# A change to a kernel

A Trainium2 kernel in raw Bass. Each change is traced through the code before it is run; then its result is given, and at the end why.

## The inputs

The reference program's inputs, by name, type and shape:

~~~text
x: float32 [4, 256, 128]
ctx_1024: float32 [4, 256, 128]
mask_BxSxS2_ik0: int32 [4, 256, 256]
L0_xattn_w_q: float32 [128, 128]
L0_xattn_w_k: float32 [128, 128]
L0_xattn_w_v: float32 [128, 128]
L0_xattn_w_o: float32 [128, 128]
L0_xattn_b_o: float32 [128]
L0_ffn_gate_w: float32 [32, 128]
L0_ffn_gate_bias: float32 [32]
L0_ffn_expert_gate: float32 [32, 64, 128]
L0_ffn_expert_up: float32 [32, 64, 128]
L0_ffn_expert_down: float32 [32, 128, 64]
L0_ffn_shared_gate: float32 [128, 128]
L0_ffn_shared_up: float32 [128, 128]
L0_ffn_shared_down: float32 [128, 128]
~~~

## The kernel

This version passes the check below. Parts that the changes do not touch are left out, as marked.

~~~python
from contextlib import ExitStack
import numpy as np
import concourse.bass as bass
from concourse import mybir
F32 = mybir.dt.float32
F32R = mybir.dt.float32r
BF16 = mybir.dt.bfloat16
I32 = mybir.dt.int32
ALU = mybir.AluOpType
ACT = mybir.ActivationFunctionType
AX = mybir.AxisListType
P = 128
B, S, D = 4, 256, 128
H, DK = 16, 8
T = B * S
NC = T // P
QC = S // P
PAIRS = H // 2
PARTS = 3
BLOCKS = 6
STACK = BLOCKS * DK
STACKM = STACK + PARTS
HALFP = P // 2
VW = 32
VSLOT = VW // 2
E, I = 32, 64
NG, GE = 4, 8
TOPK = 8
FF = E * I + 2 * I
NI = FF // P
HALF = T // 2
HC = HALF // P
MASKED = -float(2**30)
QSCALE = float(1.0 / np.sqrt(np.float32(DK)))
EPS = 1e-5
ROUTED_SCALING = 2.5
FILL = -3.0e38
TAKEN = 3.0e38
PART_RING = 4
WB_RING = 3
LAG = 3
PIECES = 4
AHEAD = 12
KSPANS = [(0, S), (S, S), (2 * S, 2 * S)]
QSPANS = [(b * S, S) for b in range(B)]
def build(nc, x, ctxT, wqT, wkT, wvT, woT, bo, maskq, maskT, gwT, gbias, wgT, wuT, wdT,
          ident, identb, ones, qk_dram, m_dram, w_dram, outT):
    with ExitStack() as ctx:
        def sb(name, shape, dt):
            return ctx.enter_context(nc.sbuf_tensor(name, shape, dt))
        def sb_twice(first, then):
            with ExitStack() as early:
                before = [early.enter_context(nc.sbuf_tensor(*t)) for t in first]
            return before, [sb(*t) for t in then]
        def psum(name, shape, dt=F32):
            return ctx.enter_context(nc.psum_tensor(name, shape, dt))
        def sem(name):
            return ctx.enter_context(nc.semaphore(name))
# ... lines 59 to 63 left out
        idb_sb = sb("idb_sb", [P, P], BF16)
        m_sb = sb("m_sb", [P, 2, B, QC, S], I32)
        mq_sb, mt_sb = m_sb[:, 0], m_sb[:, 1]
        biasq = sb("biasq", [P, B, QC, S], BF16)
# ... lines 68 to 77 left out
        xnT = sb("xnT", [P, T], F32)
        stack = sb("stack", [P, PAIRS, 2, T], BF16)
        vs = sb("vs", [P, NC, H, VW], F32)
        def vs_of(u):
            return vs[:, :, :, :].rearrange("p c (g u j) w -> p (c g) u j w", u=2, j=4)[:, :, u]
        sums = sb("sums", [P, 2, QC, S], F32)
        top = sb("top", [P, B, QC, H], F32)
        top_rest = sb("top_rest", [P, QC, H], F32)
        ntop = sb("ntop", [P, QC, PARTS, H], BF16)
        ntopT = sb("ntopT", [PARTS * H, 2, S], BF16)
        (prob,), (gate, gu, hid, hidh, hidl) = sb_twice(
            [("prob", [P, 4, 2, QC, S], F32)],
            [("gate", [P, 3, HALF], F32), ("gu", [P, 2, HALF], F32), ("hid", [P, 3, HALF], F32),
             ("hidh", [P, PART_RING, HALF], F32R), ("hidl", [P, PART_RING, HALF], F32R)])
        (ctxT_sb, qp, kp, rest_q, rest_k, wq_sb, wk_sb, wv_sb), (wdh, wdl, eneg, wfin) = sb_twice(
# ... lines 93 to 138 left out
        t_ps = psum("t_ps", [P, 2, 512])
        o_ps = psum("o_ps", [P, 512])
        m_ps = psum("m_ps", [P, 512])
        m_psb = m_ps[:, :].bitcast(BF16)
# ... lines 143 to 145 left out
        d_mq = [sem(f"loaded_maskq{b}") for b in range(B)]
        d_mt = [sem(f"loaded_maskT{b}") for b in range(B)]
        d_gw, d_gb, d_wg, d_wu, d_wd, d_ones = (sem(f"loaded_{n}") for n in ("gw", "gb", "wg", "wu", "wd", "ones"))
        q_out = [sem(f"q_parts_in_dram{b}") for b in range(B)]
        k_out = [sem(f"k_parts_in_dram{i}") for i in range(len(KSPANS))]
        stack_in = [sem(f"stacks_loaded{b}") for b in range(B)]
        m_out = [sem(f"maxima_in_dram{b}") for b in range(B)]
        m_in = [sem(f"maxima_loaded{b}") for b in range(B)]
        pool_set = sem("pool_set")
        bo_added = sem("bo_added")
        biasq_ready = sem("biasq_ready")
        biast_ready = sem("biast_ready")
        var_ready = sem("var_ready")
        rstd_ready = sem("rstd_ready")
# ... lines 160 to 162 left out
        k_ps, q_ps = sem("k_ps"), sem("q_ps")
        k_high, q_high = sem("k_high"), sem("q_high")
        k_rest, q_rest = sem("k_rest"), sem("q_rest")
        k_low, q_low = sem("k_low"), sem("q_low")
        v_ps = sem("v_ps")
        v_ready = sem("v_ready")
        dve_step = sem("dve_step")
        s_ready = sem("s_ready")
        top_ready = sem("top_ready")
        ntop_ready = sem("ntop_ready")
        ntopT_ready = sem("ntopT_ready")
# ... lines 174 to 177 left out
        m_written = sem("m_written")
        m_read = sem("m_read")
# ... lines 180 to 196 left out
        gu_ready = sem("gu_ready")
        hid_ready, hidh_ready, hidl_ready = sem("hid_ready"), sem("hidh_ready"), sem("hidl_ready")
        wd_split = sem("wd_split")
        down_done = sem("down_done")
        yT_ready = sem("yT_ready")
        stored = sem("stored")
        uses = [("xnT", 0), ("xnT", 1), ("ntop", 0), ("xnT", 2), ("xnT", 3)]
        for b in range(B):
            if b == B - 1:
                uses += [("eneg", 0)]
            if b >= 1:
                uses += [("o", b - 1, 1), ("on", b - 1), ("proj", b - 1)]
            if b + 1 < B:
                uses += [("ntop", b + 1)]
            uses += [("o", b, 0)]
            if b == B - 1:
                uses += [("wT", 0)]
            if b >= 1:
                uses += [("xn2T", b - 1), ("logit", b - 1)]
        uses += [("o", B - 1, 1), ("on", B - 1), ("proj", B - 1), ("xn2T", B - 1), ("logit", B - 1),
                 ("eneg", 1), ("wT", 1)]
        def use(*key):
            return uses.index(tuple(key))
        pair_col = [(b, p) for b in range(B) for p in range(PAIRS)]
        NP = len(pair_col)
        def chunk_of(k):
            f, i = divmod(k, NI)
            c = (i - f) % NI
            return f, c, (f * (NI - 1) + c if c < NI - 1 else None)
        LAST = NP - AHEAD
        def t_bank(n, j):
            place = (n - LAST) % 3 if n >= LAST else 2
            return t_ps[:, j, :] if place == 2 else s_ps[:, 2 * place + j, :]
        def gu_bank(r, k):
            return s_ps[:, 2 * r + k % 3, :] if k % 3 < 2 else t_ps[:, r, :]
        step_of = {chunk_of(k)[2]: k for k in range(2 * NI)}
        def span_of(b):
            return min(b, len(KSPANS) - 1)
        def k_place(i):
            return t_ps[:, 0, 0:KSPANS[i][1]]
        def q_place(b):
            return t_ps[:, 1, 0:S] if b < B - 1 else o_ps[:, 0:S]
        block = ctx.enter_context(nc.Block())
        @block.sync
        def _(sp):
            xv = x.rearrange("(c p) d -> p c d", p=P)
            sp.dma_start(x_sb[:, 0:QC, :], xv[:, 0:QC, :]).then_inc(d_x, 16)
            sp.dma_start(mq_sb[:, 0, :, :], maskq[0].rearrange("(c p) k -> p c k", p=P)).then_inc(d_mq[0], 16)
# ... lines 245 to 248 left out
            sp.dma_start(x_sb[:, QC:NC, :], xv[:, QC:NC, :]).then_inc(d_xrest, 16)
            def to_dram(which, parts, span, part, count, block, times, out):
                t0, n = span
                src = parts[:, part:part + count, t0:t0 + n]
                if times > 1:
                    src = src.broadcast_to([P, times, n])
                sp.dma_start(qk_dram[block:block + count * times, :, which, t0:t0 + n].rearrange("c r t -> r c t"),
                             src).then_inc(out, 16)
            def k_to_dram(i):
                sp.wait_ge(k_low, i + 1)
                for block, count in ((0, 3), (3, 2), (5, 1)):
                    to_dram(1, kp, KSPANS[i], 0, count, block, 1, k_out[i])
            def q_to_dram(i):
                sp.wait_ge(q_high, 2 * i + 1)
                to_dram(0, qp, QSPANS[i], 0, 1, 0, 3, q_out[i])
                sp.wait_ge(q_high, 2 * i + 2)
                to_dram(0, qp, QSPANS[i], 1, 1, 3, 2, q_out[i])
                sp.wait_ge(q_low, i + 1)
                to_dram(0, qp, QSPANS[i], 2, 1, 5, 1, q_out[i])
            def stacks_back(b):
                t0, n = QSPANS[b]
                sp.wait_ge(k_out[span_of(b)], 48)
                sp.wait_ge(q_out[b], 48)
                src = qk_dram.rearrange("c (d j p) w t -> j (c d) (p w) t", d=DK, j=2)
                for j in range(2):
                    sp.dma_start(stack[HALFP * j:HALFP * j + STACK, :, :, t0:t0 + n].rearrange("r p w t -> r (p w) t"),
                                 src[j, :, :, t0:t0 + n]).then_inc(stack_in[b], 16)
            sp.dma_start(wv_sb[:, :], wvT).then_inc(d_wv, 16)
            sp.dma_start(idb_sb[:, :], identb).then_inc(d_idb, 16)
            k_to_dram(0)
            sp.dma_start(ctxT_sb[:, S:T], ctxT[:, S:T]).then_inc(d_ctxrest, 16)
            sp.dma_start(mq_sb[:, 1, :, :], maskq[1].rearrange("(c p) k -> p c k", p=P)).then_inc(d_mq[1], 16)
            q_to_dram(0)
            stacks_back(0)
            k_to_dram(1)
            q_to_dram(1)
            stacks_back(1)
            for b in range(B):
                sp.wait_ge(ntopT_ready, b + 1)
                sp.dma_start(m_dram[b], ntopT[:, b % 2, :]).then_inc(m_out[b], 16)
                sp.wait_ge(m_out[b], 16)
                src = m_dram[b].rearrange("(c p j) t -> j c p t", c=PARTS, j=2)
                for j in range(2):
                    sp.dma_start(stack[HALFP * j + STACK:HALFP * j + STACKM, :, 0, b * S:(b + 1) * S],
                                 src[j]).then_inc(m_in[b], 16)
                if b == 0:
                    k_to_dram(2)
                    for late in range(2, B):
                        q_to_dram(late)
                        stacks_back(late)
            def store(f):
                sp.wait_ge(yT_ready, f + 1)
                sp.dma_start(outT[:, f * HALF:(f + 1) * HALF], yT[:, f * HALF:(f + 1) * HALF]).then_inc(stored, 16)
# ... lines 302 to 319 left out
        def _(pool):
            nc.gpsimd.memset(minus_half[:, :], -0.5).then_inc(pool_set, 1)
            pool.wait_ge(pool_set, 1)
            for n, (a, e) in enumerate(((0, QC), (QC, NC))):
                pool.wait_ge(var_ready, n + 1)
# ... lines 325 to 334 left out
            for b in range(2, B):
                pool.wait_ge(d_mq[b], 16)
                nc.gpsimd.tensor_scalar(biasq[:, b, :, :], mq_sb[:, b, :, :], 0.0, MASKED,
                                        ALU.is_equal, ALU.mult).then_inc(biasq_ready, 1)
            pool.dma_start(w_sb[:, :], wgT).then_inc(d_wg, 16)
            for b in range(B):
                pool.wait_ge(d_mt[b], 16)
                nc.gpsimd.tensor_scalar(biast[:, b, :, :], mt_sb[:, b, :, :], 0.0, MASKED,
                                        ALU.is_equal, ALU.mult).then_inc(biast_ready, 1)
            pool.dma_start(bo_sb[:, :], bo.partition_broadcast(P)).then_inc(d_bo, 16)
            pool.dma_start(wo_sb[:, :], woT).then_inc(d_wo, 16)
            pool.dma_start(gw_sb[:, :], gwT).then_inc(d_gw, 16)
            pool.dma_start(gb_sb[:, :], gbias.partition_broadcast(P)).then_inc(d_gb, 16)
            pool.wait_ge(d_bo, 16)
            pool.wait_ge(xn_ready, NC)
            for c in range(NC):
                last = nc.gpsimd.tensor_tensor(xb_sb[:, c, :], x_sb[:, c, :], bo_sb[:, :], ALU.add)
            last.then_inc(bo_added, 1)
            pool.wait_ge(d_gw, 16)
            nc.gpsimd.tensor_copy(gwh[:, :], gw_sb[:, :]).then_inc(gw_split, 1)
            pool.wait_ge(gw_split, 1)
            nc.gpsimd.tensor_tensor(gwl[:, :], gw_sb[:, :], gwh[:, :].bitcast(F32), ALU.subtract).then_inc(gw_split, 1)
            def rstd2_step(b):
                pool.wait_ge(var2_ready, b + 1)
                cs = slice(QC * b, QC * b + QC)
                nc.gpsimd.tensor_tensor(rstd2[:, cs], vareps2[:, cs], minus_half[:, cs], ALU.pow).then_inc(rstd2_ready, 1)
            for r, (hi, lo) in enumerate(((wgh, wgl), (wuh, wul))):
                pool.wait_ge(w_rounded, PIECES * (r + 1))
                nc.gpsimd.tensor_tensor(lo[:, :], w_sb[:, :], hi[:, :].bitcast(F32), ALU.subtract).then_inc(w_split, 1)
                if r == 0:
                    pool.wait_ge(m_in[1], 32)
                    pool.wait_ge(w_split, 1)
                    pool.dma_start(w_sb[:, :], wuT).then_inc(d_wu, 16)
                    pool.wait_ge(biasq_ready, B)
                    pool.wait_ge(biast_ready, B)
                    pool.dma_start(wd_sb[:, :, :], wdT.rearrange("(c p) d -> p c d", p=P)).then_inc(d_wd, 16)
                    rstd2_step(0)
            rstd2_step(1)
            pool.wait_ge(wd_split, PIECES)
            nc.gpsimd.tensor_tensor(wdl[:, :, :], wd_sb[:, :, :], wdh[:, :, :].bitcast(F32),
                                    ALU.subtract).then_inc(wd_split, 1)
            rstd2_step(2)
            for k in range(2 * NI):
                if k == 5:
                    rstd2_step(3)
                pool.wait_ge(hidh_ready, k + 1)
                nc.gpsimd.tensor_tensor(hidl[:, k % PART_RING, :], hid[:, k % 3, :],
                                        hidh[:, k % PART_RING, :].bitcast(F32), ALU.subtract).then_inc(hidl_ready, 1)
        @block.tensor
        def _(pe):
            def m_use(*key):
                n = use(*key)
                if n:
                    pe.wait_ge(m_read, n)
            def k_proj(i):
                t0, n = KSPANS[i]
                if i:
                    pe.wait_ge(d_ctxrest, 16)
                    pe.wait_ge(k_rest, i)
                nc.tensor.matmul(k_place(i), wk_sb[:, :], ctxT_sb[:, t0:t0 + n],
                                 start=True, stop=True).then_inc(k_ps, 1)
            def x_transposes(i):
                t0, n = QSPANS[i]
                m_use("xnT", i)
                pe.wait_ge(xn_ready, (t0 + n) // P)
                for c in range(n // P):
                    last = nc.tensor.transpose(m_ps[:, c * P:(c + 1) * P], xn[:, t0 // P + c, :], id_sb[:, :])
                last.then_inc(m_written, 1)
            def q_proj(i):
                t0, n = QSPANS[i]
                pe.wait_ge(xnT_ready, i + 1)
                if i == B - 1:
                    pe.wait_ge(v_ready, 4)
                elif i:
                    pe.wait_ge(q_rest, i)
                nc.tensor.matmul(q_place(i), wq_sb[:, :], xnT[:, t0:t0 + n],
                                 start=True, stop=True).then_inc(q_ps, 1)
            def keep_warm(count):
                pe.wait_ge(v_ready, 4)
                for _ in range(count):
                    nc.tensor.matmul(o_ps[:, :], idb_sb[:, :], biasq[:, 0, :, :], start=True, stop=True)
            def v_proj(i):
                pe.wait_ge(v_ready if i else d_wv, 2 * i if i else 16)
                for c in range(4):
                    last = nc.tensor.matmul(o_ps[:, c * P:(c + 1) * P],
                                            ctxT_sb[:, (4 * i + c) * P:(4 * i + c + 1) * P], wv_sb[:, :],
                                            start=True, stop=True)
                last.then_inc(v_ps, 1)
            def scores(n):
                b, p = pair_col[n]
                t0 = b * S
                r = 2 * (n % 2)
                if n >= 2:
                    pe.wait_ge(top_ready, n - 1)
                if p == 0:
                    pe.wait_ge(biasq_ready, b + 1)
                    pe.wait_ge(stack_in[b], 32)
                heads = 2 if n < AHEAD else 1
                for j in range(heads):
                    nc.tensor.matmul(s_ps[:, r + j, :], idb_sb[:, :], biasq[:, b, :, :],
                                     start=True, stop=False, skip_group_check=True)
                for c in range(QC):
                    for j in range(2):
                        rows = slice(HALFP * j, HALFP * j + STACK)
                        last = nc.tensor.matmul(s_ps[:, r + j, c * S:(c + 1) * S],
                                                stack[rows, p, 0, t0 + c * P:t0 + (c + 1) * P],
                                                stack[rows, p, 1, t0:t0 + S],
                                                start=(j >= heads and c == 0), stop=True, skip_group_check=True)
                last.then_inc(s_ready, 1)
            def scores_t(n):
                b, p = pair_col[n]
                t0 = b * S
                if n == 0:
                    pe.wait_ge(k_rest, len(KSPANS))
                    pe.wait_ge(q_rest, B - 1)
                    pe.wait_ge(d_ones, 32)
                if p == 0:
                    pe.wait_ge(biast_ready, b + 1)
                    pe.wait_ge(m_in[b], 32)
                def mask(j):
                    if n >= LAST + 2:
                        pe.wait_ge(p_ready, 2 * (n - 3) + j + 1)
                    elif n >= LAST:
                        pe.wait_ge(top_ready, n - LAST + NP - 1)
                    elif n >= 1:
                        pe.wait_ge(p_ready, 2 * (n - 1) + j + 1)
                    nc.tensor.matmul(t_bank(n, j), idb_sb[:, :], biast[:, b, :, :],
                                     start=True, stop=False, skip_group_check=True)
                def product(j, c):
                    rows = slice(HALFP * j, HALFP * j + STACKM)
                    return nc.tensor.matmul(t_bank(n, j)[:, c * S:(c + 1) * S],
                                            stack[rows, p, 1, t0 + c * P:t0 + (c + 1) * P],
                                            stack[rows, p, 0, t0:t0 + S],
                                            start=False, stop=True, skip_group_check=True)
                if n + AHEAD < NP:
                    mask(0)
                    mask(1)
                    product(0, 0)
                    product(1, 0)
                    product(0, 1).then_inc(t_ready, 1)
                    product(1, 1).then_inc(t_ready, 1)
                else:
                    for j in range(2):
                        mask(j)
                        product(j, 0)
                        product(j, 1).then_inc(t_ready, 1)
            def pv(q):
                b, g, u = q // 4, q // 2 % 2, q % 2
                pe.wait_ge(p_ready, 4 * q + 4)
                if q == 0:
                    pe.wait_ge(v_ready, 4)
                    pe.wait_ge(q_rest, B)
                    pe.wait_ge(pool_set, 2)
                if b >= 1 and u == 0:
                    pe.wait_ge(oT_ready, 2 * (b - 1) + g + 1)
                for c in range(QC):
                    for j in range(4):
                        n = 2 * q + j // 2
                        last = nc.tensor.matmul(o_ps[VW * j:VW * (j + 1), g * S:(g + 1) * S],
                                                vs[:, QC * b + c, 8 * g + 4 * u + j, :],
                                                prob[:, n % 4, j % 2, c, :],
                                                start=(u == 0 and c == 0), stop=(u == 1 and c == QC - 1),
                                                skip_group_check=True)
                last.then_inc(pv_done, 1)
            def ntop_transpose(b):
                m_use("ntop", b)
                pe.wait_ge(ntop_ready, b + 1)
                for c in range(QC):
                    last = nc.tensor.transpose(m_psb[0:PARTS * H, c * P:(c + 1) * P], ntop[:, c, :, :], idb_sb[:, :])
                last.then_inc(m_written, 1)
            def o_transpose(b, half):
                m_use("o", b, half)
                pe.wait_ge(oT_ready, 2 * b + half + 1)
                for c in range(QC):
                    last = nc.tensor.transpose(m_ps[:, c * P:(c + 1) * P], oT[:, half, c * P:(c + 1) * P], id_sb[:, :])
                last.then_inc(m_written, 1)
            def on_transpose(b):
                m_use("on", b)
                pe.wait_ge(o_ready, 2 * b + 2)
                for c in range(QC):
                    last = nc.tensor.transpose(m_ps[:, c * P:(c + 1) * P], o_sb[:, QC * b + c, :], id_sb[:, :])
                last.then_inc(m_written, 1)
            def out_proj(b):
                m_use("proj", b)
                pe.wait_ge(onT_ready, b + 1)
                if b == 0:
                    pe.wait_ge(d_wo, 16)
                for c in range(QC):
                    last = nc.tensor.matmul(m_ps[:, c * P:(c + 1) * P], onT[:, c * P:(c + 1) * P], wo_sb[:, :],
                                            start=True, stop=True)
                last.then_inc(m_written, 1)
            def xn2_transpose(b):
                m_use("xn2T", b)
# ... lines 528 to 548 left out
            def w_transpose(f):
                m_use("wT", f)
                pe.wait_ge(wfin_ready, f + 1)
                for c in range(HC):
                    last = nc.tensor.transpose(m_ps[0:E, c * P:(c + 1) * P], wfin[:, c, :], id_sb[:, :])
                last.then_inc(m_written, 1)
            def y_bank(f):
                return o_ps if f == 0 else m_ps
# ... lines 557 to 566 left out
            def gate_up(k):
# ... lines 568 to 576 left out
                for r, (hi, lo, ready, free) in enumerate(((wgh, wgl, g_ready, gate_ready),
# ... lines 578 to 582 left out
                    nc.tensor.matmul(out, hi[:, w], xl[:, t], start=False, stop=False)
                    nc.tensor.matmul(out, lo[:, w], xh[:, t], start=False, stop=True).then_inc(ready, 1)
            def down(k):
                f, c, _ = chunk_of(k)
# ... lines 587 to 593 left out
                nc.tensor.matmul(out, wdh[:, c, :], l, start=False, stop=(k % NI == NI - 1),
                                 skip_group_check=True).then_inc(down_done, 1)
            pe.wait_ge(d_wk, 16)
            pe.wait_ge(d_ctx, 16)
# ... lines 598 to 602 left out
            k_proj(1)
            v_proj(0)
            x_transposes(1)
            k_proj(2)
            q_proj(1)
            pe.wait_ge(d_idb, 16)
            for n in range(AHEAD - 1):
                scores(n)
                if n == PAIRS + 1:
                    ntop_transpose(0)
                    v_proj(1)
                    x_transposes(2)
                    q_proj(2)
            keep_warm(12)
            x_transposes(3)
            keep_warm(4)
            q_proj(3)
            late = {0: (AHEAD - 1,), 1: (AHEAD,), 2: (AHEAD + 1, AHEAD + 2)}
            for n in range(NP):
                b, p = pair_col[n]
                if n not in late and n + AHEAD < NP:
                    scores(n + AHEAD)
                scores_t(n)
                for m in late.get(n, ()):
                    scores(m)
                if n >= 2 and n % 2 == 0:
                    pv(n // 2 - 1)
                if (b, p) == (B - 1, 0):
                    eneg_transpose(0)
                if b >= 1 and p == 1:
                    o_transpose(b - 1, 1)
                if b >= 1 and p == 2:
                    on_transpose(b - 1)
                if b >= 1 and p == 3:
                    out_proj(b - 1)
                if p == 4 and b + 1 < B:
                    ntop_transpose(b + 1)
                if p == 5:
                    o_transpose(b, 0)
                if (b, p) == (B - 1, 6):
                    w_transpose(0)
                if b >= 1 and p == 6:
                    xn2_transpose(b - 1)
                if b >= 1 and p == 7:
                    logits(b - 1)
            gate_up(0)
# ... lines 649 to 663 left out
        def _(act):
            def high_part(i, ps, place, span, parts, high, scale):
                t0, n = span
                act.wait_ge(ps, i + 1)
                nc.scalar.activation(parts[:, 0, t0:t0 + n], place, ACT.Copy, scale=scale).then_inc(high, 1)
            def mid_part(i, span, parts, high, rest_ready, rest):
                t0, n = span
                act.wait_ge(rest_ready, i + 1)
                nc.scalar.activation(parts[:, 1, t0:t0 + n], rest[:, 0:n], ACT.Copy).then_inc(high, 1)
            def v_copy(i):
                act.wait_ge(v_ps, i + 1)
                for u in range(2):
                    src = o_ps[:, :].rearrange("p (c u j d) -> p c u j d", u=2, j=4, d=DK)[:, :, u]
                    nc.scalar.activation(vs_of(u)[:, 8 * i:8 * i + 8, :, u * VSLOT:u * VSLOT + DK], src,
                                         ACT.Copy).then_inc(v_ready, 1)
            def xnT_copy(i):
                t0, n = QSPANS[i]
                act.wait_ge(m_written, use("xnT", i) + 1)
                nc.scalar.activation(xnT[:, t0:t0 + n], m_ps[:, 0:n], ACT.Copy).then_inc(m_read, 1)
                act.wait_ge(m_read, use("xnT", i) + 1)
                act.sem_inc(xnT_ready, 1)
            def ntopT_copy(b):
                act.wait_ge(m_written, use("ntop", b) + 1)
                if b >= 2:
                    act.wait_ge(m_out[b - 2], 16)
                nc.scalar.activation(ntopT[:, b % 2, :], m_psb[0:PARTS * H, 0:S], ACT.Copy).then_inc(m_read, 1)
                act.wait_ge(m_read, use("ntop", b) + 1)
                act.sem_inc(ntopT_ready, 1)
            def exp(n):
                if n >= 4:
                    act.wait_ge(pv_done, (n - 4) // 2 + 1)
                for j in range(2):
                    act.wait_ge(t_ready, 2 * n + j + 1)
                    nc.scalar.activation(prob[:, n % 4, j, :, :].rearrange("p c q -> p (c q)"), t_bank(n, j),
                                         ACT.Exp).then_inc(p_ready, 1)
            def oT_copy(h):
                act.wait_ge(pv_done, 2 * h + 2)
                if h >= 2:
                    act.wait_ge(m_written, use("o", h // 2 - 1, h % 2) + 1)
                nc.scalar.activation(oT[:, h % 2, :], o_ps[:, h % 2 * S:(h % 2 + 1) * S], ACT.Copy).then_inc(oT_ready, 1)
            def onT_copy(b):
                act.wait_ge(m_written, use("on", b) + 1)
                nc.scalar.activation(onT[:, :], m_ps[:, 0:S], ACT.Copy).then_inc(m_read, 1)
                act.wait_ge(m_read, use("on", b) + 1)
                act.sem_inc(onT_ready, 1)
            def xh_copy(b):
                act.wait_ge(m_written, use("xn2T", b) + 1)
                nc.scalar.activation(xh[:, b * S:(b + 1) * S], m_ps[:, 0:S], ACT.Copy).then_inc(xh_ready, 1)
            def eneg_step(b):
                act.wait_ge(m_written, use("logit", b) + 1)
                nc.scalar.activation(eneg[0:E, b * S:(b + 1) * S], m_ps[0:E, 0:S], ACT.Exp, scale=-1.0).then_inc(m_read, 1)
                act.wait_ge(m_read, use("logit", b) + 1)
                act.sem_inc(eneg_ready, 1)
            def w_rows_copy(f):
                act.wait_ge(m_written, use("wT", f) + 1)
                nc.scalar.activation(w_rows[0:E, f * HALF:(f + 1) * HALF], m_ps[0:E, 0:HALF], ACT.Copy).then_inc(m_read, 1)
                act.wait_ge(m_read, use("wT", f) + 1)
                act.sem_inc(w_rows_ready, 1)
# ... lines 722 to 736 left out
            def wd_high(i):
                if i == 0:
                    for out in q_out + k_out:
                        act.wait_ge(out, 48)
                    act.wait_ge(v_ps, 2)
                    act.wait_ge(d_wd, 16)
                c = slice(i * FF // PIECES, (i + 1) * FF // PIECES)
                nc.scalar.activation(wdh[:, :, :].rearrange("p c d -> p (c d)")[:, c],
                                     wd_sb[:, :, :].rearrange("p c d -> p (c d)")[:, c], ACT.Copy).then_inc(wd_split, 1)
            def y_copy(f):
                act.wait_ge(down_done, (f + 1) * NI)
                bank = o_ps if f == 0 else m_ps
                nc.scalar.activation(yT[:, f * HALF:(f + 1) * HALF], bank[:, :], ACT.Copy).then_inc(yT_ready, 1)
            def k_high_part(i):
                high_part(i, k_ps, k_place(i), KSPANS[i], kp, k_high, 1.0)
            def k_mid_part(i):
                mid_part(i, KSPANS[i], kp, k_high, k_rest, rest_k)
            def q_high_part(i):
                high_part(i, q_ps, q_place(i), QSPANS[i], qp, q_high, QSCALE)
            def q_mid_part(i):
                mid_part(i, QSPANS[i], qp, q_high, q_rest, rest_q[:, i % 2, :])
            for i in range(2):
# ... lines 759 to 768 left out
            for b in range(B):
                act.dma_start(mt_sb[:, b, :, :], maskT[b].rearrange("(c p) k -> p c k", p=P)).then_inc(d_mt[b], 16)
            for j in range(2):
                act.dma_start(stack[HALFP * j + STACK:HALFP * j + STACKM, :, 1, :],
                              ones.rearrange("c (p t) -> c p t", p=PAIRS)).then_inc(d_ones, 16)
            ntopT_copy(0)
            v_copy(1)
            xnT_copy(2)
            k_mid_part(2)
            q_high_part(2)
            q_mid_part(2)
            xnT_copy(3)
            q_high_part(3)
            q_mid_part(3)
            for n in range(NP):
                b, p = pair_col[n]
                exp(n)
                if n >= 4 and n % 4 == 0:
                    oT_copy(n // 4 - 1)
                if 2 <= n < 2 + PIECES:
                    w_high(0, n - 2)
                if 12 <= n < 12 + PIECES:
                    w_high(1, n - 12)
                if 16 <= n < 16 + PIECES:
                    wd_high(n - 16)
                if b >= 1 and p == 2:
                    onT_copy(b - 1)
                if p == 4 and b + 1 < B:
                    ntopT_copy(b + 1)
                if (b, p) == (B - 1, 6):
                    w_rows_copy(0)
                if b >= 1 and p == 6:
                    xh_copy(b - 1)
                if b >= 1 and p == 7:
                    eneg_step(b - 1)
# ... lines 804 to 816 left out
        def _(dve):
            chain = [0]
            def link(ins):
                chain[0] += 1
                ins.then_inc(dve_step, 1)
                dve.wait_ge(dve_step, chain[0])
# ... lines 823 to 827 left out
            def keys_left(b):
                if b >= 2:
                    dve.wait_ge(biasq_ready, b + 1)
                cs = slice(QC * b, QC * b + QC)
                link(nc.vector.tensor_reduce(top_bias[:, cs], biasq[:, b, :, :], AX.X, ALU.max))
                link(nc.vector.tensor_scalar(any_key[:, cs], top_bias[:, cs], MASKED, None, ALU.is_gt))
# ... lines 834 to 841 left out
            def normalise(i):
                a, e = QSPANS[i][0] // P, sum(QSPANS[i]) // P
                dve.wait_ge(rstd_ready, min(i, 1) + 1)
                link(nc.vector.tensor_tensor(rs[:, a:e], rstd[:, a:e], any_key[:, a:e], ALU.mult))
                for c in range(a, e):
                    nc.vector.tensor_scalar(xn[:, c, :], x_sb[:, c, :], mean_var[:, c, 0:1], rs[:, c:c + 1],
                                            ALU.subtract, ALU.mult).then_inc(xn_ready, 1)
            def rest_step(i, place, span, parts, high, rest_ready, rest, scale):
                t0, n = span
                dve.wait_ge(high, 2 * i + 1)
                nc.vector.scalar_tensor_tensor(out=rest[:, 0:n], in0=place, scalar=scale,
                                               in1=parts[:, 0, t0:t0 + n], op0=ALU.mult,
                                               op1=ALU.subtract).then_inc(rest_ready, 1)
            def low_step(i, span, parts, high, rest_ready, rest, low):
                t0, n = span
                dve.wait_ge(high, 2 * i + 2)
                dve.wait_ge(rest_ready, i + 1)
                nc.vector.tensor_tensor(parts[:, 2, t0:t0 + n], rest[:, 0:n], parts[:, 1, t0:t0 + n],
                                        ALU.subtract).then_inc(low, 1)
            def row_max(n):
                b, p = pair_col[n]
                r = 2 * (n % 2)
                dve.wait_ge(s_ready, n + 1)
                if n >= AHEAD:
                    dve.wait_ge(top_ready, n - 1)
                    for c in range(QC):
                        nc.vector.tensor_tensor_reduce(
                            sums[:, n % 2, c, :], s_ps[:, r + 1, c * S:(c + 1) * S], biasq[:, b, c, :], 1.0, -3.0e38,
                            ALU.add, ALU.max, top[:, b, c, 2 * p + 1:2 * p + 2])
                    nc.vector.tensor_reduce(top[:, b, :, 2 * p],
                                            s_ps[:, r, :].rearrange("q (c k) -> q c k", c=QC),
                                            AX.X, ALU.max).then_inc(top_ready, 1)
                    return
                nc.vector.tensor_reduce(top[:, b, :, 2 * p:2 * p + 2].rearrange("q c j -> q j c"),
                                        s_ps[:, r:r + 2, :].rearrange("q j (c k) -> q j c k", c=QC),
                                        AX.X, ALU.max).then_inc(top_ready, 1)
            def minus_top(b):
                dve.wait_ge(top_ready, PAIRS * (b + 1))
                if b >= 1:
                    dve.wait_ge(m_written, use("ntop", b - 1) + 1)
                link(nc.vector.tensor_scalar(ntop[:, :, 0, :], top[:, b, :, :], -1.0, None, ALU.mult))
                link(nc.vector.scalar_tensor_tensor(out=top_rest[:, :, :], in0=top[:, b, :, :], scalar=-1.0,
                                                    in1=ntop[:, :, 0, :], op0=ALU.mult, op1=ALU.subtract))
                link(nc.vector.tensor_copy(ntop[:, :, 1, :], top_rest[:, :, :]))
                nc.vector.tensor_tensor(ntop[:, :, 2, :], top_rest[:, :, :], ntop[:, :, 1, :],
                                        ALU.subtract).then_inc(ntop_ready, 1)
            def divide(b, half):
                n = use("o", b, half)
                dve.wait_ge(m_written, n + 1)
                src = m_ps[:, 0:S].rearrange("q (c h w) -> q c h w", c=QC, w=VSLOT)
                link(nc.vector.reciprocal(zinv[:, :, :], src[:, :, :, DK]))
                dst = o_sb[:, QC * b:QC * b + QC, half * D // 2:(half + 1) * D // 2]
                link(nc.vector.tensor_tensor(dst.rearrange("q c (h d) -> q c h d", d=DK), src[:, :, :, 0:DK],
                                             zinv[:, :, :].unsqueeze(3).broadcast_to([P, QC, H // 2, DK]), ALU.mult))
                dve.sem_inc(m_read, 1)
                dve.sem_inc(o_ready, 1)
            def x1_add(b):
                dve.wait_ge(m_written, use("proj", b) + 1)
                if b == 0:
                    dve.wait_ge(bo_added, 1)
# ... lines 902 to 906 left out
            def x1_moments(b):
                moments(QC * b, QC * b + QC, x1, stats2, mean_var2, vareps2, var2_ready)
# ... lines 909 to 960 left out
                def chosen_scores():
                    link(nc.vector.scalar_tensor_tensor(out=wsel[:, cs, :], in0=eleft[:, cs, :], scalar=TAKEN,
                                                        in1=score[:, cs, :], op0=ALU.is_equal, op1=ALU.mult))
                    link(nc.vector.tensor_reduce(wsum[:, cs], wsel[:, cs, :], AX.X, ALU.add))
# ... lines 965 to 989 left out
            def k_rest_step(i):
                rest_step(i, k_place(i), KSPANS[i], kp, k_high, k_rest, rest_k, 1.0)
            def k_low_step(i):
                low_step(i, KSPANS[i], kp, k_high, k_rest, rest_k, k_low)
            def q_rest_step(i):
                rest_step(i, q_place(i), QSPANS[i], qp, q_high, q_rest, rest_q[:, i % 2, :], QSCALE)
            def q_low_step(i):
                low_step(i, QSPANS[i], qp, q_high, q_rest, rest_q[:, i % 2, :], q_low)
# ... lines 998 to 1011 left out
            k_rest_step(1)
            k_low_step(1)
            q_rest_step(1)
            q_low_step(1)
            for n in range(PAIRS):
                row_max(n)
            minus_top(0)
            keys_left(2)
            normalise(2)
            k_rest_step(2)
            row_max(PAIRS)
            q_rest_step(2)
            k_low_step(2)
            q_low_step(2)
            keys_left(3)
            normalise(3)
            row_max(PAIRS + 1)
            q_rest_step(3)
            row_max(PAIRS + 2)
            q_low_step(3)
            row_max(PAIRS + 3)
            first_routing = {0: (0, 1), 1: (2, 3), 2: (4,), 4: (5, 6)}
            for n in range(NP):
                b, p = pair_col[n]
                if n + AHEAD < NP:
                    row_max(n + AHEAD)
                    if (n + AHEAD) % PAIRS == PAIRS - 1:
                        minus_top((n + AHEAD) // PAIRS)
                if b >= 1 and p == 1:
                    divide(b - 1, 1)
                if b >= 1 and p == 3:
                    x1_add(b - 1)
                    x1_moments(b - 1)
                if b >= 1 and p == 5:
# ... lines 1046 to 1060 left out
_OUT = "outT"
def kernel(**inputs):
# ... lines 1063 to 1067 left out
    def in_turn(w):
        return w.reshape(2, 4, 2, DK, D).transpose(0, 2, 1, 3, 4).reshape(D, D)
    def by_feature(w):
        return in_turn(w).reshape(PAIRS, 2, DK, D).transpose(3, 2, 1, 0).reshape(D, D)
# ... lines 1072 to 1090 left out
    }
    arrays = {f"in_{k}": np.ascontiguousarray(v) for k, v in arrays.items()}
    nc = bacc.Bacc("TRN2", target_bir_lowering=False, num_devices=1)
    args = [nc.dram_tensor(k, v.shape, mybir.dt.from_np(v.dtype), kind="ExternalInput").ap()
            for k, v in arrays.items()]
    scratch = [nc.dram_tensor("qk_blocks", [BLOCKS, P, 2, T], BF16, kind="Internal").ap(),
               nc.dram_tensor("maxima", [B, PARTS * H, S], BF16, kind="Internal").ap(),
               nc.dram_tensor("routing", [2, E, HALF], F32, kind="Internal").ap()]
    out = nc.dram_tensor(_OUT, [D, T], F32, kind="ExternalOutput").ap()
    build(nc, *args, *scratch, out)
    r = run_bass_kernel_spmd(nc, [arrays], core_ids=[0])
    return r.results[0][_OUT].T.reshape(B, S, D)
~~~

## The check

Each version is built for the chip and then run in the instruction-level simulator with its race detector on. The run must end, and the outputs must be finite and agree with the reference within bounds. A version can fail by a data race, a semaphore race, a deadlock, NaN or inf, wrong values, a read of memory that it has not written, or a refusal by the build. The simulator fills memory that was never written with NaN and refuses most reads of bytes that still belong to an earlier tile. The race detector takes semaphore waits and drains, with what follows from them, as order. Queue order serves between TensorE's matmuls and transposes, except in the row-tile case below; on another engine it does not order a compute instruction's write after an earlier compute instruction's read, whatever the distance. It also counts as data races, when nothing orders them, two engines on one PSUM bank and 32-partition quadrant, reads included; two matmuls from different row tiles of one tiling mode into one bank and quadrant; and two Pool instructions in which different Q7 cores both read or both write the same 16 partitions, the cores being counted from each operand's start partition. A wait on an engine's compute instruction covers its earlier compute instructions. Most reads of SBUF or PSUM bytes last written under another tensor's name are refused, padding included.

## Change 1, to the kernel above

~~~diff
--- before.py
+++ after.py
@@ -41,6 +41,7 @@
 LAG = 3
 PIECES = 4
 AHEAD = 12
+MAXIMA = [(0, 0, H // 2), (0, H // 2, H // 2)] + [(b, 0, H) for b in range(1, B)]
 KSPANS = [(0, S), (S, S), (2 * S, 2 * S)]
 QSPANS = [(b * S, S) for b in range(B)]
 def build(nc, x, ctxT, wqT, wkT, wvT, woT, bo, maskq, maskT, gwT, gbias, wgT, wuT, wdT,
@@ -83,7 +84,7 @@
         sums = sb("sums", [P, 2, QC, S], F32)
         top = sb("top", [P, B, QC, H], F32)
         top_rest = sb("top_rest", [P, QC, H], F32)
-        ntop = sb("ntop", [P, QC, PARTS, H], BF16)
+        ntop = sb("ntop", [P, QC, PARTS * H], BF16)
         ntopT = sb("ntopT", [PARTS * H, 2, S], BF16)
         (prob,), (gate, gu, hid, hidh, hidl) = sb_twice(
             [("prob", [P, 4, 2, QC, S], F32)],
@@ -149,8 +150,8 @@
         q_out = [sem(f"q_parts_in_dram{b}") for b in range(B)]
         k_out = [sem(f"k_parts_in_dram{i}") for i in range(len(KSPANS))]
         stack_in = [sem(f"stacks_loaded{b}") for b in range(B)]
-        m_out = [sem(f"maxima_in_dram{b}") for b in range(B)]
-        m_in = [sem(f"maxima_loaded{b}") for b in range(B)]
+        m_out = [sem(f"maxima_in_dram{g}") for g in range(len(MAXIMA))]
+        m_in = [sem(f"maxima_loaded{g}") for g in range(len(MAXIMA))]
         pool_set = sem("pool_set")
         bo_added = sem("bo_added")
         biasq_ready = sem("biasq_ready")
@@ -200,15 +201,17 @@
         down_done = sem("down_done")
         yT_ready = sem("yT_ready")
         stored = sem("stored")
-        uses = [("xnT", 0), ("xnT", 1), ("ntop", 0), ("xnT", 2), ("xnT", 3)]
+        uses = [("xnT", 0), ("xnT", 1), ("ntop", 0), ("ntop", 1), ("xnT", 2), ("xnT", 3)]
         for b in range(B):
             if b == B - 1:
                 uses += [("eneg", 0)]
             if b >= 1:
                 uses += [("o", b - 1, 1), ("on", b - 1), ("proj", b - 1)]
-            if b + 1 < B:
-                uses += [("ntop", b + 1)]
+            if 1 <= b < B - 1:
+                uses += [("ntop", b + 2)]
             uses += [("o", b, 0)]
+            if b == 0:
+                uses += [("ntop", 2)]
             if b == B - 1:
                 uses += [("wT", 0)]
             if b >= 1:
@@ -235,7 +238,7 @@
         def k_place(i):
             return t_ps[:, 0, 0:KSPANS[i][1]]
         def q_place(b):
-            return t_ps[:, 1, 0:S] if b < B - 1 else o_ps[:, 0:S]
+            return t_ps[:, 1, 0:S] if b < 2 else o_ps[:, 0:S]
         block = ctx.enter_context(nc.Block())
         @block.sync
         def _(sp):
@@ -283,15 +286,16 @@
             k_to_dram(1)
             q_to_dram(1)
             stacks_back(1)
-            for b in range(B):
-                sp.wait_ge(ntopT_ready, b + 1)
-                sp.dma_start(m_dram[b], ntopT[:, b % 2, :]).then_inc(m_out[b], 16)
-                sp.wait_ge(m_out[b], 16)
-                src = m_dram[b].rearrange("(c p j) t -> j c p t", c=PARTS, j=2)
+            for g, (b, h0, heads) in enumerate(MAXIMA):
+                sp.wait_ge(ntopT_ready, g + 1)
+                sp.dma_start(m_dram[g, 0:PARTS * heads, :], ntopT[0:PARTS * heads, g % 2, :]).then_inc(m_out[g], 16)
+                sp.wait_ge(m_out[g], 16)
+                src = m_dram[g, 0:PARTS * heads, :].rearrange("(c p j) t -> j c p t", c=PARTS, j=2)
+                pairs = slice(h0 // 2, (h0 + heads) // 2)
                 for j in range(2):
-                    sp.dma_start(stack[HALFP * j + STACK:HALFP * j + STACKM, :, 0, b * S:(b + 1) * S],
-                                 src[j]).then_inc(m_in[b], 16)
-                if b == 0:
+                    sp.dma_start(stack[HALFP * j + STACK:HALFP * j + STACKM, pairs, 0, b * S:(b + 1) * S],
+                                 src[j]).then_inc(m_in[g], 16)
+                if g == 1:
                     k_to_dram(2)
                     for late in range(2, B):
                         q_to_dram(late)
@@ -362,7 +366,7 @@
                 pool.wait_ge(w_rounded, PIECES * (r + 1))
                 nc.gpsimd.tensor_tensor(lo[:, :], w_sb[:, :], hi[:, :].bitcast(F32), ALU.subtract).then_inc(w_split, 1)
                 if r == 0:
-                    pool.wait_ge(m_in[1], 32)
+                    pool.wait_ge(m_in[2], 32)
                     pool.wait_ge(w_split, 1)
                     pool.dma_start(w_sb[:, :], wuT).then_inc(d_wu, 16)
                     pool.wait_ge(biasq_ready, B)
@@ -403,16 +407,16 @@
             def q_proj(i):
                 t0, n = QSPANS[i]
                 pe.wait_ge(xnT_ready, i + 1)
-                if i == B - 1:
+                if i == 2:
                     pe.wait_ge(v_ready, 4)
                 elif i:
                     pe.wait_ge(q_rest, i)
                 nc.tensor.matmul(q_place(i), wq_sb[:, :], xnT[:, t0:t0 + n],
                                  start=True, stop=True).then_inc(q_ps, 1)
             def keep_warm(count):
-                pe.wait_ge(v_ready, 4)
+                pe.wait_ge(q_rest, 2)
                 for _ in range(count):
-                    nc.tensor.matmul(o_ps[:, :], idb_sb[:, :], biasq[:, 0, :, :], start=True, stop=True)
+                    nc.tensor.matmul(t_ps[:, 1, :], idb_sb[:, :], biasq[:, 0, :, :], start=True, stop=True)
             def v_proj(i):
                 pe.wait_ge(v_ready if i else d_wv, 2 * i if i else 16)
                 for c in range(4):
@@ -446,11 +450,13 @@
                 t0 = b * S
                 if n == 0:
                     pe.wait_ge(k_rest, len(KSPANS))
-                    pe.wait_ge(q_rest, B - 1)
+                    pe.wait_ge(q_rest, 2)
                     pe.wait_ge(d_ones, 32)
                 if p == 0:
                     pe.wait_ge(biast_ready, b + 1)
-                    pe.wait_ge(m_in[b], 32)
+                for g, (its_batch, h0, _) in enumerate(MAXIMA):
+                    if (b, 2 * p) == (its_batch, h0):
+                        pe.wait_ge(m_in[g], 32)
                 def mask(j):
                     if n >= LAST + 2:
                         pe.wait_ge(p_ready, 2 * (n - 3) + j + 1)
@@ -496,11 +502,13 @@
                                                 start=(u == 0 and c == 0), stop=(u == 1 and c == QC - 1),
                                                 skip_group_check=True)
                 last.then_inc(pv_done, 1)
-            def ntop_transpose(b):
-                m_use("ntop", b)
-                pe.wait_ge(ntop_ready, b + 1)
+            def ntop_transpose(g):
+                heads = MAXIMA[g][2]
+                m_use("ntop", g)
+                pe.wait_ge(ntop_ready, g + 1)
                 for c in range(QC):
-                    last = nc.tensor.transpose(m_psb[0:PARTS * H, c * P:(c + 1) * P], ntop[:, c, :, :], idb_sb[:, :])
+                    last = nc.tensor.transpose(m_psb[0:PARTS * heads, c * P:(c + 1) * P],
+                                               ntop[:, c, 0:PARTS * heads], idb_sb[:, :])
                 last.then_inc(m_written, 1)
             def o_transpose(b, half):
                 m_use("o", b, half)
@@ -606,18 +614,18 @@
             k_proj(2)
             q_proj(1)
             pe.wait_ge(d_idb, 16)
-            for n in range(AHEAD - 1):
+            for n in range(PAIRS + 2):
                 scores(n)
-                if n == PAIRS + 1:
+                if n == PAIRS // 2 + 1:
                     ntop_transpose(0)
+                if n == PAIRS // 2 + 2:
                     v_proj(1)
-                    x_transposes(2)
-                    q_proj(2)
-            keep_warm(12)
-            x_transposes(3)
+            ntop_transpose(1)
             keep_warm(4)
-            q_proj(3)
-            late = {0: (AHEAD - 1,), 1: (AHEAD,), 2: (AHEAD + 1, AHEAD + 2)}
+            x_transposes(2)
+            q_proj(2)
+            keep_warm(4)
+            late = {0: (10,), 1: (11,), 2: (12,), 3: (13,), 4: (14,), 5: (15, 16), 6: (17, 18), 7: (19,)}
             for n in range(NP):
                 b, p = pair_col[n]
                 if n not in late and n + AHEAD < NP:
@@ -625,6 +633,9 @@
                 scores_t(n)
                 for m in late.get(n, ()):
                     scores(m)
+                if n == 0:
+                    x_transposes(3)
+                    q_proj(3)
                 if n >= 2 and n % 2 == 0:
                     pv(n // 2 - 1)
                 if (b, p) == (B - 1, 0):
@@ -635,10 +646,12 @@
                     on_transpose(b - 1)
                 if b >= 1 and p == 3:
                     out_proj(b - 1)
-                if p == 4 and b + 1 < B:
-                    ntop_transpose(b + 1)
+                if p == 4 and 1 <= b < B - 1:
+                    ntop_transpose(b + 2)
                 if p == 5:
                     o_transpose(b, 0)
+                if (b, p) == (0, 6):
+                    ntop_transpose(2)
                 if (b, p) == (B - 1, 6):
                     w_transpose(0)
                 if b >= 1 and p == 6:
@@ -682,12 +695,13 @@
                 nc.scalar.activation(xnT[:, t0:t0 + n], m_ps[:, 0:n], ACT.Copy).then_inc(m_read, 1)
                 act.wait_ge(m_read, use("xnT", i) + 1)
                 act.sem_inc(xnT_ready, 1)
-            def ntopT_copy(b):
-                act.wait_ge(m_written, use("ntop", b) + 1)
-                if b >= 2:
-                    act.wait_ge(m_out[b - 2], 16)
-                nc.scalar.activation(ntopT[:, b % 2, :], m_psb[0:PARTS * H, 0:S], ACT.Copy).then_inc(m_read, 1)
-                act.wait_ge(m_read, use("ntop", b) + 1)
+            def ntopT_copy(g):
+                rows = PARTS * MAXIMA[g][2]
+                act.wait_ge(m_written, use("ntop", g) + 1)
+                if g >= 2:
+                    act.wait_ge(m_out[g - 2], 16)
+                nc.scalar.activation(ntopT[0:rows, g % 2, :], m_psb[0:rows, 0:S], ACT.Copy).then_inc(m_read, 1)
+                act.wait_ge(m_read, use("ntop", g) + 1)
                 act.sem_inc(ntopT_ready, 1)
             def exp(n):
                 if n >= 4:
@@ -772,17 +786,19 @@
                 act.dma_start(stack[HALFP * j + STACK:HALFP * j + STACKM, :, 1, :],
                               ones.rearrange("c (p t) -> c p t", p=PAIRS)).then_inc(d_ones, 16)
             ntopT_copy(0)
+            k_mid_part(2)
             v_copy(1)
+            ntopT_copy(1)
             xnT_copy(2)
-            k_mid_part(2)
             q_high_part(2)
             q_mid_part(2)
-            xnT_copy(3)
-            q_high_part(3)
-            q_mid_part(3)
             for n in range(NP):
                 b, p = pair_col[n]
                 exp(n)
+                if n == 0:
+                    xnT_copy(3)
+                    q_high_part(3)
+                    q_mid_part(3)
                 if n >= 4 and n % 4 == 0:
                     oT_copy(n // 4 - 1)
                 if 2 <= n < 2 + PIECES:
@@ -793,8 +809,10 @@
                     wd_high(n - 16)
                 if b >= 1 and p == 2:
                     onT_copy(b - 1)
-                if p == 4 and b + 1 < B:
-                    ntopT_copy(b + 1)
+                if p == 4 and 1 <= b < B - 1:
+                    ntopT_copy(b + 2)
+                if (b, p) == (0, 6):
+                    ntopT_copy(2)
                 if (b, p) == (B - 1, 6):
                     w_rows_copy(0)
                 if b >= 1 and p == 6:
@@ -875,15 +893,18 @@
                 nc.vector.tensor_reduce(top[:, b, :, 2 * p:2 * p + 2].rearrange("q c j -> q j c"),
                                         s_ps[:, r:r + 2, :].rearrange("q j (c k) -> q j c k", c=QC),
                                         AX.X, ALU.max).then_inc(top_ready, 1)
-            def minus_top(b):
-                dve.wait_ge(top_ready, PAIRS * (b + 1))
-                if b >= 1:
-                    dve.wait_ge(m_written, use("ntop", b - 1) + 1)
-                link(nc.vector.tensor_scalar(ntop[:, :, 0, :], top[:, b, :, :], -1.0, None, ALU.mult))
-                link(nc.vector.scalar_tensor_tensor(out=top_rest[:, :, :], in0=top[:, b, :, :], scalar=-1.0,
-                                                    in1=ntop[:, :, 0, :], op0=ALU.mult, op1=ALU.subtract))
-                link(nc.vector.tensor_copy(ntop[:, :, 1, :], top_rest[:, :, :]))
-                nc.vector.tensor_tensor(ntop[:, :, 2, :], top_rest[:, :, :], ntop[:, :, 1, :],
+            def minus_top(g):
+                b, h0, heads = MAXIMA[g]
+                h = slice(h0, h0 + heads)
+                dve.wait_ge(top_ready, PAIRS * b + (h0 + heads) // 2)
+                if g >= 1:
+                    dve.wait_ge(m_written, use("ntop", g - 1) + 1)
+                parts = ntop[:, :, 0:PARTS * heads].rearrange("q c (a h) -> q c a h", a=PARTS)
+                link(nc.vector.tensor_scalar(parts[:, :, 0, :], top[:, b, :, h], -1.0, None, ALU.mult))
+                link(nc.vector.scalar_tensor_tensor(out=top_rest[:, :, h], in0=top[:, b, :, h], scalar=-1.0,
+                                                    in1=parts[:, :, 0, :], op0=ALU.mult, op1=ALU.subtract))
+                link(nc.vector.tensor_copy(parts[:, :, 1, :], top_rest[:, :, h]))
+                nc.vector.tensor_tensor(parts[:, :, 2, :], top_rest[:, :, h], parts[:, :, 1, :],
                                         ALU.subtract).then_inc(ntop_ready, 1)
             def divide(b, half):
                 n = use("o", b, half)
@@ -1015,13 +1036,15 @@
             q_low_step(1)
             for n in range(PAIRS):
                 row_max(n)
-            minus_top(0)
+                if n == PAIRS // 2 - 1:
+                    minus_top(0)
+                    k_rest_step(2)
+            minus_top(1)
             keys_left(2)
             normalise(2)
-            k_rest_step(2)
             row_max(PAIRS)
+            k_low_step(2)
             q_rest_step(2)
-            k_low_step(2)
             q_low_step(2)
             keys_left(3)
             normalise(3)
@@ -1036,7 +1059,7 @@
                 if n + AHEAD < NP:
                     row_max(n + AHEAD)
                     if (n + AHEAD) % PAIRS == PAIRS - 1:
-                        minus_top((n + AHEAD) // PAIRS)
+                        minus_top((n + AHEAD) // PAIRS + 1)
                 if b >= 1 and p == 1:
                     divide(b - 1, 1)
                 if b >= 1 and p == 3:
@@ -1094,7 +1117,7 @@
     args = [nc.dram_tensor(k, v.shape, mybir.dt.from_np(v.dtype), kind="ExternalInput").ap()
             for k, v in arrays.items()]
     scratch = [nc.dram_tensor("qk_blocks", [BLOCKS, P, 2, T], BF16, kind="Internal").ap(),
-               nc.dram_tensor("maxima", [B, PARTS * H, S], BF16, kind="Internal").ap(),
+               nc.dram_tensor("maxima", [len(MAXIMA), PARTS * H, S], BF16, kind="Internal").ap(),
                nc.dram_tensor("routing", [2, E, HALF], F32, kind="Internal").ap()]
     out = nc.dram_tensor(_OUT, [D, T], F32, kind="ExternalOutput").ap()
     build(nc, *args, *scratch, out)
~~~

### Trace

1. Hunks in order.
 - `MAXIMA` is added: five groups, (0,0,8), (0,8,8), (1,0,16), (2,0,16), (3,0,16).
 - `ntop` becomes flat, `[P, QC, 48]`, with the same bytes. `m_out` and `m_in` become five semaphores each.
 - `uses` is reordered for the bank `m_ps`; `q_place(2)` moves from `t_ps` bank 1 to `o_ps`.
 - SP: the maxima loop goes by group, with `pairs` slices.
 - Pool: `m_in[1]` becomes `m_in[2]`.
 - PE: waits change in `q_proj`, `keep_warm`, `scores_t` and `ntop_transpose`. The prologue and `late` are rearranged, and batch 3's x transposes and q projection go into trip 0.
 - ACT: `ntopT_copy` goes by group; `k_mid_part(2)` is earlier, and batch 3's q copies follow `exp(0)`.
 - DVE: `minus_top` goes by group; `k_rest_step(2)` is earlier.
 - `maxima` gets five blocks in DRAM.

2. Does `uses` match PE's order on `m_ps`? The list begins xnT0=0, xnT1=1, ntop0=2, ntop1=3, xnT2=4, xnT3=5, o(0,0)=6, ntop2=7, o(0,1)=8, on0=9, proj0=10, ntop3=11, o(1,0)=12. PE issues ntop0 after `scores(5)`, ntop1 after `scores(9)`, then x2. In the loop come x3 at n=0, o(0,0) at n=5, ntop2 at n=6, o(0,1) at n=9, on0 at 10, proj0 at 11, ntop3 at 12 and o(1,0) at 13. They agree. In batch 2, ntop4 follows proj1 at n=20. Batch 3 has no ntop in either place.

3. Shapes and rows. For eight heads `parts` views columns 0:24 as 3 by 8, so column 8a+h is written for every a in 0..2. The transpose reads exactly `ntop[:, c, 0:24]` and fills 24 rows of `m_psb`; ACT copies those rows. SP views 24 rows as `(c p j)`, c=3, p=4, j=2; the destination is 3 rows, four pairs, 256 columns. Group 1 has `pairs` 4:8, matching heads 8:16. With sixteen heads the old layout returns. Every read row has been written, and no operand changes engine or memory.

4. Can `minus_top(1)` overwrite columns still being transposed? It waits `m_written` >= 3, which is ntop0's transpose; PE had waited `ntop_ready` >= 1, so the last write of group 0 is ordered too. `minus_top(2)` waits for 4, `minus_top(3)` for 8, `minus_top(4)` for 12. The maxima counts are 4, 8, 16, 24 and 32. Loop calls at n=3, 11, 19 give (15//8)+1=2, then 3, then 4. Reuse of `top_rest` by group 2 lies behind the same chain.

5. `ntopT` slots go 0,1,0,1,0. Group 2 waits `m_out[0]`, group 3 `m_out[1]`, group 4 `m_out[2]`, each 16, a full DMA count; the Trainium skill's DMA page says only the full increment means the data landed. Each store was issued after `ntopT_ready`, so the older ACT write is covered as well. The loads into `stack` wait `m_out[g]`.

6. Does `scores_t` await the right maxima? At n=0, (0,0) meets group 0; at n=4, (0,8) meets group 1; at n=8, 16 and 24 groups 2, 3 and 4. Group 1's DMA writes pairs 4 to 7 while trips 0 to 3 read pairs 0 to 3: disjoint. `scores` reads only rows 0:48 of each half, below row `STACK`.

7. The bank `o_ps`. `q_proj(2)` waits `v_ready` 4, hence both halves of `v_copy(1)`. `q_proj(3)` takes the `elif` and waits `q_rest` 3; `q_rest_step(2)` itself waited `q_high` 5, so ACT's and DVE's reads are both over. `pv(0)` waits `q_rest` 4. The moved place is closed on both sides.

8. `t_ps`. `keep_warm` writes bank 1 after `q_rest` 2, when q(1)'s ACT and DVE reads are over. No later q uses the bank, so `scores_t(0)` needs only `q_rest` 2 for bank 1 and `k_rest` 3 for bank 0. Warm matmuls and masks are in TensorE queue order, and both use all 128 rows. The warm matmuls' operands were already awaited for `scores(0)`.

9. `k_rest_step(2)` overwrites `rest_k`, read by `k_low_step(1)` on DVE. Queue order is no help there, but `minus_top(0)` between them has `link`, whose wait on `dve_step` covers earlier instructions. ACT's `k_mid_part(1)` is covered by `k_high` >= 5: that value needs all four earlier increments. `k_high_part(2)` is in unprinted ACT lines, which precede `ntopT_copy(0)`. The reuse of `rest_q` slots 0 and 1 likewise lies past links.

10. Prologue deadlock? DVE does maxima 0 to 3, group 0, `k_rest_step(2)`, maxima 4 to 7, group 1. PE does scores 0 to 5, ntop0 and `scores(6)`, then `v_proj(1)`. `scores(6)` needs five maxima; `row_max(4)` depends only on `scores(4)`. `k_mid_part(2)` needs `k_rest` 3, already reachable, and ACT then does `v_copy(1)`. Next, `scores(9)` needs eight maxima. Group 1 needs ntop0's transpose, issued earlier. x2 needs `normalise(2)`, which stands before `row_max(8)`. `q_rest_step(2)` needs q(2), which PE issues without anything later from DVE.

11. First loop trips. `scores_t(0)` precedes `scores(10)`, which needs `row_max(8)`; then x3 needs `normalise(3)`, before `row_max(9)`. ACT finishes `exp(0)`, then copies x3 and q(3). `scores(11)` needs `row_max(9)`, `scores(12)` at n=2 needs `row_max(10)`, which follows `q_rest_step(3)`; that depends on PE's trip 0 only. `pv(0)` needs `exp(1)`, after `q_mid_part(3)`, which needs `q_rest` 4. No cycle.

12. Middle trips. `late` supplies 10 to 19 once each, and n=8 continues at 20. At n=5, `scores(16)` needs `stack_in[2]`; SP reaches it after group 1, k(2) and q(2), all fed by PE's work before trip 0. `minus_top(2)` needs `row_max(15)`, from n=5, so ntop2 at n=6 is fed. Group 2 reaches SP after `stacks_back(3)`, which does not depend on it.

13. ntop2 also waits `m_read` 7, from `divide(0, 0)`, whose call is left out. Were it in DVE's trip 7 after `row_max(19)`, PE would hang, since `scores(19)` is issued at n=7. But for b=1 the earlier passing PE order already had `xn2T` at n=14 wait on `divide(1, 0)` before `scores(27)` at n=15; a call after `row_max` at p=7 would have hung there. So the printed evidence puts it by p=6, where `row_max(18)` is served by `scores(18)`, issued before ntop2. A special case for batch 0 cannot be seen.

14. Pool's `m_in[2]` is batch 1's, as `m_in[1]` was. It needs ACT only up to n=6, and ACT's second weight rounding begins at n=12. `wd_high` still waits all `q_out`, so the later q(3) is covered before its parts in `qp` are overwritten.

15. No fault is found. The riskiest access is `q_proj(3)` on `o_ps`, now closed by `pe.wait_ge(q_rest, i)`; the riskiest wait is ntop2 at n=6, where the `divide` call is unprinted. The forecast is a pass.

Verdict before the run: it passes the check (chance of passing: 87 in 100).

### Result

The version passed the check.

## Why change 1 passed

A near version failed with a data race:

~~~text
PsumBankConflict: PSUM bank conflict (core 0): Activation READ(o_ps) and the earlier PE WRITE(o_ps) both use PSUM bank 6, partitions 0-31, and nothing orders them: the earlier instruction is PE instruction #92 and engine Activation is only synchronized with PE instructions through #88.
Prior Instruction I-481 :  PE Matmult out=[dt.float32@o_ps_set:[[512, 128], [1, 512]]] in=[dt.bfloat16@biasq_set:[[2048, 128], [1, 512]], dt.bfloat16@idb_sb_set:[[128, 128], [1, 128]]] start_tensor_calc=True stop_tensor_calc=True tile_size=(128, 128) tile_position=(0, 0) 
[cut]
~~~

From that version to this one:

~~~diff
--- before.py
+++ after.py
@@ -415,7 +415,7 @@
                                  start=True, stop=True).then_inc(q_ps, 1)
             def keep_warm(count):
-                pe.wait_ge(v_ready, 4)
+                pe.wait_ge(q_rest, 2)
                 for _ in range(count):
-                    nc.tensor.matmul(o_ps[:, :], idb_sb[:, :], biasq[:, 0, :, :], start=True, stop=True)
+                    nc.tensor.matmul(t_ps[:, 1, :], idb_sb[:, :], biasq[:, 0, :, :], start=True, stop=True)
             def v_proj(i):
                 pe.wait_ge(v_ready if i else d_wv, 2 * i if i else 16)
~~~

The place most easily broken is the warm-up after `q_proj(2)`. That projection now writes `o_ps[:, 0:S]`, and a second `keep_warm(4)` follows it at once on PE, while ACT (`q_high_part(2)`) and DVE (`q_rest_step(2)`) still have to read the bank.

The line that keeps it right targets `t_ps[:, 1, :]`, behind `pe.wait_ge(q_rest, 2)`. `rest_step` waits for `high`, so `q_rest` at 2 means that both engines' reads of batches 0 and 1 in that bank are over.

The near version kept `o_ps[:, :]` and `pe.wait_ge(v_ready, 4)`, which covers only `v_copy`. Its message names a warm matmul (`biasq`, `idb_sb`) as PE #92 and ACT as synchronized through #88. The four from #89 to #92 fit `keep_warm(4)` after `q_proj(2)`; the ACT read is likely `q_high_part(2)`, which waits only for `q_ps`. The warm matmuls would also overwrite the projection.

In the kernel before the change, warm matmuls came before the only q projection in `o_ps`, `q_proj(3)`, and after both `v_proj` calls, so `v_ready` sufficed. The deciding rule, two engines on one PSUM bank and quadrant without order, is in the message and in the Trainium skill's PSUM page.

The trace in hindsight. Step 8 decided it: `q_rest` 2 closes the warm matmuls' new bank. Step 7 closed `o_ps` without saying that warm matmuls left there would hit `q_proj(2)`'s result, which is the near version's fault.

Step 10 is false in "`row_max(4)` depends only on `scores(4)`": in DVE's queue `k_rest_step(2)` stands before it and waits `k_high` 5. The next words of the step partly supply this, and the wait can be met if ACT issues `k_high_part(2)` before `ntopT_copy(0)`.

Step 9 placed that call in unprinted lines, and step 13 inferred the unprinted `divide` call from the earlier kernel. The run settles that neither deadlocks in the simulator; it settles nothing about a chip.

To carry over. When a projection moves into a PSUM bank that dummy warm-up matmuls also write, check each warm-up call issued after the projection: its wait must cover every engine's read of that bank, or it must use a bank whose readers have finished.
